# A change to a kernel

A Trainium2 kernel in Tile for eight cores. Each change is traced through the code before it is run; then its result is given, and at the end why.

## The inputs

From the reference program:

~~~python
kernel_name = 'mk_adj_ffn_d1_adj_r2_2343b5'
~~~

The reference program's inputs, by name, type and shape, before any split over the cores:

~~~text
x: bfloat16 [2048, 512]
adj: bfloat16 [2048, 2048]
L0_gnn_W: bfloat16 [8, 512, 64]
L0_gnn_a1: bfloat16 [8, 64]
L0_gnn_a2: bfloat16 [8, 64]
L0_gnn_W1: bfloat16 [256, 512]
L0_gnn_b1: bfloat16 [256]
L0_gnn_W2: bfloat16 [128, 256]
L0_gnn_b2: bfloat16 [128]
L0_gnn_W3: bfloat16 [256, 128]
L0_gnn_b3: bfloat16 [256]
L0_gnn_W4: bfloat16 [512, 256]
L0_gnn_b4: bfloat16 [512]
L0_ffn_gate_W: bfloat16 [512, 8]
L0_ffn_gate_b: bfloat16 [8]
L0_ffn_expert_W: bfloat16 [8, 512, 512]
L0_ffn_expert_b: bfloat16 [8, 512]
~~~

## The kernel

This version passes the check below.

~~~python
import numpy as np
import ml_dtypes
from concourse import mybir
from concourse.replica_groups import get_cc_xor_peer_info
BF = mybir.dt.bfloat16
F32 = mybir.dt.float32
ALU = mybir.AluOpType
AF = mybir.ActivationFunctionType
AX = mybir.AxisListType
ENG = mybir.EngineType
GROUPS = [list(range(8))]
N, F, H, D = 2048, 512, 8, 64
R = 256
def input_shard_spec():
    rows = ("core_a", "core_b", "hbm")
    return {"x": (rows, None), "adj": (rows, None)}
NOSYNC = mybir.DependencyClass.NoSync
SYNC = mybir.DependencyClass.Sync
def after(tc, inst, dep, why):
    tc.add_manual_dep(inst.ins, dep.ins.name, mybir.DependencyInfo(SYNC, mybir.DependencyReason.DATA), reason=why)
def plan(order, split, nb, dl, x0=3.0, x1=5.7, act0=2.5, dve0=0.4, pool0=3.0):
    n = len(order)
    eng = dict(A=act0, V=dve0, P=pool0, T=-0.6)
    ev = []
    nxt = 0
    nB = 0
    half = 2 if split else 1
    rl = 1.01 if split else 1.86
    zfree = [0.0] * half
    zready = []
    relud = {}
    masks = []
    mains = []
    Es = []
    left_z = []
    xt = {j: (x0 if i < n // 2 else x1) for i, j in enumerate(order)}
    ndone = 0
    t = -0.6
    DT = 0.02
    end = 0
    curC = None
    while ndone < n or Es:
        if eng['A'] <= t and zready and zready[0][0] <= t:
            _, j, p = zready.pop(0)
            ev.append((t, 'relu', j, p))
            eng['A'] = t + rl
            zfree[p] = t + rl + 0.15
            relud[j] = relud.get(j, 0) + 1
            if relud[j] == half:
                masks.append((t + rl + 0.1, j))
        if eng['P'] <= t and t < dl and masks and min(masks)[0] <= t:
            m = min(masks); masks.remove(m)
            ev.append((t, 'mask', m[1], 'p'))
            eng['P'] = t + 4.05
            mains.append((max(t + 4.2, xt[m[1]]), m[1]))
        if eng['V'] <= t:
            r = [m for m in masks if m[0] <= t]
            pool_soon = t < dl and eng['P'] <= t + 0.6
            if r and not (pool_soon and len(r) == 1 and nxt < n and n - nxt > nb - nB):
                m = min(r); masks.remove(m)
                ev.append((t, 'mask', m[1], 'v'))
                eng['V'] = t + 1.15
                mains.append((max(t + 1.3, xt[m[1]]), m[1]))
            elif nxt < n and n - nxt > nb - nB:
                j = order[nxt]; nxt += 1
                ev.append((t, 'ts', j, None))
                eng['V'] = t + (2.8 if len(ev) == 0 else 1.6)
                masks.append((t + 1.6, j))
        if eng['T'] <= t:
            if not left_z and nB < nb and nxt < n:
                if zfree[0] <= t:
                    j = order[nxt]; nxt += 1; nB += 1
                    left_z = [(j, p) for p in range(half)]
                    Es.append((xt[j], j))
            if left_z and zfree[left_z[0][1]] <= t:
                j, p = left_z.pop(0)
                ev.append((t, 'z', j, p))
                eng['T'] = t + 0.48
                zready.append((t + 0.48, j, p))
                zfree[p] = 1e9
            else:
                rm = [m for m in mains if m[0] <= t]
                re = [m for m in Es if m[0] <= t]
                if rm:
                    m = min(rm); mains.remove(m)
                    ev.append((t, 'main', m[1], None))
                    eng['T'] = t + 0.54
                    ndone += 1
                    end = t + 0.54
                elif re:
                    m = min(re); Es.remove(m)
                    ev.append((t, 'E', m[1], None))
                    eng['T'] = t + 0.54
                    end = t + 0.54
                elif t > x0 and ndone < n - 1:
                    ev.append((t, 'W', None, None))
                    eng['T'] = t + 0.14
        t += DT
        if t > 60: return ev, 99
    return ev, end
def kernel(tc, ins, outs):
    nc = tc.nc
    with tc.manual_schedule(), tc.sbuf_pool(name="sb", bufs=1) as sb:
        body(tc, nc, ins, outs[0], sb)
def body(tc, nc, ins, out, sb):
    with tc.psum_pool(name="ps", bufs=1) as ps:
        with tc.sbuf_pool(name="fr", bufs=1) as fr:
            env = front(tc, nc, ins, sb, fr, ps)
            attention(tc, nc, sb, env, ps)
    rest(tc, nc, out, sb, env)
def front(tc, nc, ins, sb, fr, ps):
    V, A, P, T = nc.vector, nc.scalar, nc.gpsimd, nc.tensor
    def load(name, shape, src, eng=None, dt=BF, pool=None):
        t = (pool or sb).tile(shape, dt, name=name)
        (eng or nc.sync).dma_start(out=t[:], in_=src)
        return t
    x = sb.tile([128, 2, F], BF, name="x")
    nc.sync.dma_start(out=x[:, 0], in_=ins["x"][0:128])
    nc.scalar.dma_start(out=x[:, 1], in_=ins["x"][128:256])
    W = load("W", [128, H, 4, D], ins["L0_gnn_W"].rearrange("h (p k) d -> p h k d", p=128), A, pool=fr)
    ident_d = nc.inline_tensor(np.eye(128).astype(ml_dtypes.bfloat16), name="ident_c")
    ident = load("ident", [128, 128], ident_d[:])
    a2 = load("a2", [128, H, D], ins["L0_gnn_a2"][:, :].unsqueeze(0).broadcast_to([128, H, D]), pool=fr)
    a1 = load("a1", [128, H, D], ins["L0_gnn_a1"][:, :].unsqueeze(0).broadcast_to([128, H, D]), pool=fr)
    adj = load("adj", [128, 2, N], ins["adj"].rearrange("(t p) j -> p t j", p=128), pool=fr)
    W1 = load("W1", [128, 2, 512], ins["L0_gnn_W1"].rearrange("(t p) f -> p t f", p=128))
    W2 = load("W2", [128, 256], ins["L0_gnn_W2"][:, :])
    W3 = load("W3", [128, 2, 128], ins["L0_gnn_W3"].rearrange("(t p) f -> p t f", p=128))
    W4 = load("W4", [128, 4, 256], ins["L0_gnn_W4"].rearrange("(t p) f -> p t f", p=128))
    b4 = load("b4", [128, F], ins["L0_gnn_b4"][:].unsqueeze(0).broadcast_to([128, F]))
    bcol = sb.tile([128, 5], BF, name="bcol")
    nc.sync.dma_start(out=bcol[:, 0:2], in_=ins["L0_gnn_b1"].rearrange("(t p) -> p t", p=128))
    nc.sync.dma_start(out=bcol[:, 2:3], in_=ins["L0_gnn_b2"].rearrange("(t p) -> p t", p=128))
    nc.sync.dma_start(out=bcol[:, 3:5], in_=ins["L0_gnn_b3"].rearrange("(t p) -> p t", p=128))
    bcf = sb.tile([128, 5], F32, name="bcf")
    gW = load("gW", [128, 4, 8], ins["L0_ffn_gate_W"].rearrange("(p k) e -> p k e", p=128))
    gb = load("gb", [1, 8], ins["L0_ffn_gate_b"][:].unsqueeze(0))
    eb = load("eb", [8, F], ins["L0_ffn_expert_b"][:, :])
    tri_d = nc.inline_tensor(np.broadcast_to(np.tril(np.ones((8, 8)), -1), (128, 8, 8)).astype(np.float32).copy(), name="tri_c")
    tri = load("tri", [128, 8, 8], tri_d[:], dt=F32)
    fin = [sb.tile([128, 8, n], BF, name=f"fin{n}_{i}") for i, n in enumerate((F, F // 2, F // 2))]
    hf = sb.tile([128, 2], F32, name="hf")
    V.memset(hf[:], -0.5)
    neg1 = sb.tile([128, 1], F32, name="neg1")
    V.memset(neg1[:], -1.0)
    ones1 = sb.tile([1, 128], BF, name="ones1")
    V.memset(ones1[:], 1.0)
    ones128 = sb.tile([128, 128], BF, name="ones128")
    V.memset(ones128[:], 1.0)
    zeros128 = fr.tile([128, 128], BF, name="zeros128")
    V.memset(zeros128[:], 0.0)
    ones512 = fr.tile([128, 512], BF, name="ones512")
    V.memset(ones512[:], 1.0)
    wpad = sb.tile([128, 2, 2, 128], BF, name="wpad")
    V.memset(wpad[:], 0.0)
    gpad = fr.tile([128, 16, 128], BF, name="gpad")
    V.memset(gpad[:], 0.0)
    P.memset(fin[1][:], 0.0)
    P.memset(fin[2][:], 0.0)
    xc = sb.tile([128, 2, F], BF, name="xc")
    st = sb.tile([128, 2, 6], F32, name="l1st")
    mv = sb.tile([128, 2, 2], F32, name="l1mv")
    rs = sb.tile([128, 2], F32, name="l1rs")
    xcT = sb.tile([128, 4, R], BF, name="xcT")
    adjT = sb.tile([128, 16, R], BF, name="adjT")
    W1T = sb.tile([128, 4, 256], BF, name="W1T")
    W2T = sb.tile([128, 2, 128], BF, name="W2T")
    W3T = sb.tile([128, 256], BF, name="W3T")
    W4T = sb.tile([128, 2, 512], BF, name="W4T")
    whb = fr.tile([128, 2, H, D], BF, name="whb")
    dsr = sb.tile([128, 2, 2, 8], F32, name="dsr")
    dss = sb.tile([128, 2, 2, 8], F32, name="dss")
    ed = sb.tile([128, 2, 8], F32, name="ed")
    edr = sb.tile([128, 2, 8], F32, name="edr")
    g = sb.tile([128, 16], F32, name="g")
    X = [sb.tile([128, H, D + 1], BF, name=f"X{t}") for t in range(2)]
    Xa = [sb.tile([128, 8, H, D + 1], BF, name=f"Xa{t}") for t in range(2)]
    ga = sb.tile([128, 8, 16], F32, name="ga")
    wz = sb.tile([128, 512], BF, name="wz")
    gT = sb.tile([128, 16, 128], BF, name="gT")
    wb = sb.tile([128, H, R], BF, name="wb")
    xb = sb.tile([128, 2, F], F32, name="xb")
    xcv = xc[:].rearrange("p t (f k) -> p t f k", k=4)
    def tposes(jobs, dst, copy):
        pt = ps.tile([128, 1024], BF, name="B", bufs=4)[:, 0:len(jobs) * 128]
        for q, src in enumerate(jobs):
            T.transpose(pt[:, q * 128:(q + 1) * 128], src, ident[:])
        copy(out=dst, in_=pt)
    order = [2 * r + t for t in range(2) for r in range(8)]
    def group(gg):
        pt = ps.tile([128, 4, R], BF, name="B", bufs=4)
        for q in range(4):
            j = order[4 * gg + q]
            for it in range(2):
                T.transpose(pt[:, q, it * 128:(it + 1) * 128], adj[:, it, j * 128:(j + 1) * 128], ident[:])
        return pt
    def group_out(gg, pt):
        j = order[4 * gg]
        V.tensor_scalar(out=adjT[:, j:j + 7:2], in0=pt[:], scalar1=0.0, scalar2=None, op0=ALU.is_gt)
    def keep_warm(tile, n):
        for _ in range(n):
            T.matmul(tile, ones128[:], ones512[:], start=True, stop=True)
    warm = ps.tile([128, 2, 512], F32, name="A", bufs=2)[:, 0]
    keep_warm(warm, 6)
    for t in range(2):
        V.bn_stats(out=st[:, t], in_=x[:, t])
        V.bn_aggr(out=mv[:, t], in_=st[:, t])
        V.tensor_scalar(out=xc[:, t], in0=x[:, t], scalar1=mv[:, t, 0:1], scalar2=None, op0=ALU.subtract)
        tposes([xcv[:, t, :, k] for k in range(4)], xcT[:, :, t * 128:(t + 1) * 128], A.copy)
        keep_warm(warm, 1 + t)
    V.tensor_scalar(out=rs[:], in0=mv[:, :, 1], scalar1=1e-5, scalar2=None, op0=ALU.add)
    P.tensor_tensor(out=rs[:], in0=rs[:], in1=hf[:, 0:2], op=ALU.pow)
    for t in range(2):
        m = ps.tile([128, 2, 512], F32, name="A", bufs=2)[:, 0].rearrange("p (h d) -> p h d", d=D)
        for k in range(4):
            T.matmul(m, xcT[:, k, t * 128:(t + 1) * 128], W[:, :, k], start=(k == 0), stop=(k == 3))
        A.copy(out=whb[:, t], in_=m)
    adjp = [group(gg) for gg in range(4)]
    prod = fr.tile([128, 2, 2, H, D], BF, name="prod")
    for t in range(2):
        P.tensor_tensor(out=prod[:, t, 1], in0=whb[:, t], in1=a1[:], op=ALU.mult)
    P.memset(fin[0][:], 0.0)
    for t in range(2):
        V.tensor_tensor(out=prod[:, t, 0], in0=whb[:, t], in1=a2[:], op=ALU.mult)
        V.tensor_reduce(out=dsr[:, t, 0], in_=prod[:, t, 0], axis=AX.X, op=ALU.add)
    for t in range(2):
        V.tensor_scalar(out=dss[:, t, 0], in0=dsr[:, t, 0], scalar1=rs[:, t:t + 1], scalar2=None, op0=ALU.mult)
    for t in range(2):
        V.tensor_reduce(out=dsr[:, t, 1], in_=prod[:, t, 1], axis=AX.X, op=ALU.add)
    for t in range(2):
        V.tensor_scalar(out=dss[:, t, 1], in0=dsr[:, t, 1], scalar1=rs[:, t:t + 1], scalar2=None, op0=ALU.mult)
    A.activation(out=g[:].rearrange("p (t h) -> p t h", t=2), in_=dss[:, :, 0], func=AF.Exp, scale=-0.8)
    A.activation(out=ed[:], in_=dss[:, :, 0], func=AF.Exp)
    wv = wpad[:].rearrange("p t u (q c) -> p t u q c", c=32)
    for u in range(2):
        A.activation(out=wv[:, :, u, :, u], in_=dss[:, :, 1, u:8:2], func=AF.Exp, scale=-0.8)
    wzt = ps.tile([128, 2, 512], F32, name="A", bufs=2)
    keep_warm(wzt[:, 1], 5)
    pt = wzt[:, 0].bitcast(BF)[:, 0:512]
    for q, (u, t) in enumerate([(0, 0), (0, 1), (1, 0), (1, 1)]):
        T.transpose(pt[:, q * 128:(q + 1) * 128], wpad[:, t, u], ident[:])
    A.copy(out=wz[:], in_=pt)
    def scaled(t):
        V.tensor_scalar(out=edr[:, t], in0=ed[:, t], scalar1=rs[:, t:t + 1], scalar2=None, op0=ALU.mult)
        V.tensor_copy(out=X[t][:, :, D], in_=ed[:, t])
        V.tensor_tensor(out=X[t][:, :, 0:D], in0=whb[:, t], in1=edr[:, t].unsqueeze(2).broadcast_to([128, H, D]), op=ALU.mult)
    scaled(0)
    group_out(0, adjp[0])
    cc_cm = tc.collective(replica_groups=GROUPS, shared_outs=[Xa[0][:], ga[:], Xa[1][:]], sems=3)
    cc = cc_cm.__enter__()
    ig = cc.remote_dma_broadcast_einops(ga[:], g[:], remote_sem=cc.sems[1], repeat="R p f -> S p R f")
    i0 = cc.remote_dma_broadcast_einops(Xa[0][:].rearrange("p r h d -> p r (h d)"), X[0][:].rearrange("p h d -> p (h d)"),
                                        remote_sem=cc.sems[0], repeat="R p f -> S p R f")
    cc.wait_inc(cc.sems[1], ig, acquire=[ga[:]])
    for t in range(2):
        A.copy(out=gpad[:].rearrange("p (t r) (q c) -> p t r q c", t=2, c=32)[:, t, :, :, 0:2],
               in_=ga[:].rearrange("p r (t q c) -> p t r q c", t=2, q=4)[:, t])
    pw = [ps.tile([128, 2, 512], F32, name="A", bufs=2) for q in range(2)]
    for q in range(4):
        T.matmul(pw[q // 2][:, q % 2], ones128[32 * q:32 * q + 32], wz[32 * q:32 * q + 32], start=True, stop=True)
    for q in range(2):
        A.copy(out=wb[:, 4 * q:4 * q + 4].rearrange("p h i -> p (h i)"), in_=pw[q][:].rearrange("p a b -> p (a b)"))
    scaled(1)
    i1 = cc.remote_dma_broadcast_einops(Xa[1][:].rearrange("p r h d -> p r (h d)"), X[1][:].rearrange("p h d -> p (h d)"),
                                        remote_sem=cc.sems[2], repeat="R p f -> S p R f")
    trig = cc.last_trigger
    cc.wait_inc(cc.sems[0], i0, acquire=[Xa[0][:]])
    cc.wait_inc(cc.sems[2], i1, acquire=[Xa[1][:]])
    cc_cm.__exit__(None, None, None)
    eW = sb.tile([128, 8, 4, F], BF, name="eW")
    for e in range(8):
        d = nc.sync.dma_start(out=eW[:, e], in_=ins["L0_ffn_expert_W"][e].rearrange("(p k) f -> p k f", p=128))
        after(tc, d, trig, "exchange first")
    group_out(1, adjp[1])
    for u in range(2):
        tposes([gpad[:, 8 * u + q] for q in range(8)], gT[:, 8 * u:8 * u + 8], A.copy)
    P.tensor_copy(out=bcf[:], in_=bcol[:])
    for t in range(2):
        P.tensor_tensor(out=xb[:, t], in0=x[:, t], in1=b4[:], op=ALU.add)
    return dict(locals())
def attention(tc, nc, sb, env, ps):
    V, A, P, T = nc.vector, nc.scalar, nc.gpsimd, nc.tensor
    (fin, hf, neg1, ones1, order, ident, adjT, W1, W2, W3, W4, W1T, W2T, W3T, W4T, Xa, ga, wz, gT, wb, xb, bcol, bcf, gW, gb, eb, tri, eW) = (env[k] for k in (
        "fin hf neg1 ones1 order ident adjT W1 W2 W3 W4 W1T W2T W3T W4T Xa ga wz gT wb xb bcol bcf gW gb eb tri eW").split())
    enc = sb.tile([128, 2, H, D], BF, name="enc")
    with tc.sbuf_pool(name="at", bufs=1) as at:
        ev, _ = plan(order, True, 9, 25)
        M, PP, Z = {}, {}, {}
        po = [[ps.tile([128, 512], F32, name="B", bufs=4) for b in range(2)] for it in range(2)]
        for _ in range(4):
            T.matmul(po[0][0][:], env["zeros128"][:], env["ones512"][:], start=True, stop=True, skip_group_check=True)
        group_out, adjp, first_ts = env["group_out"], env["adjp"], True
        started = set()
        left = {(it, b): sum(1 for e in ev if e[1] in ("main", "E")) for it in range(2) for b in range(2)}
        def acc(it, b, lhsT, rhs, c0, c1, last):
            if (it, b) not in started:
                started.add((it, b))
                T.matmul(po[it][b][:], env["zeros128"][:], env["ones512"][:], start=True, stop=False, skip_group_check=True)
            T.matmul(po[it][b][:, c0:c1], lhsT, rhs, start=False, stop=last, skip_group_check=True)
        for _, what, j, eng in ev:
            r, t = (j // 2, j % 2) if j is not None else (0, 0)
            if what == "z":
                Z[j, eng] = ps.tile([128, 2, 512], F32, name="A", bufs=2)
                for u in range(2):
                    q = 2 * eng + u
                    T.matmul(Z[j, eng][:, u], gT[32 * q:32 * q + 32, t * 8 + r], wz[32 * q:32 * q + 32], start=True, stop=True)
            elif what == "relu":
                if eng == 0:
                    M[j] = at.tile([128, H, R], BF, name="M", bufs=4)
                A.activation(out=M[j][:, 4 * eng:4 * eng + 4].rearrange("p h i -> p (h i)"), in_=Z[j, eng][:].rearrange("p q i -> p (q i)"),
                             func=AF.Relu, bias=neg1[:])
            elif what == "ts":
                M[j] = at.tile([128, H, R], BF, name="M", bufs=4)
                for h in range(H):
                    V.tensor_scalar(out=M[j][:, h], in0=wb[:, h], scalar1=ga[:, r, t * 8 + h:t * 8 + h + 1], scalar2=1.0,
                                    op0=ALU.mult, op1=ALU.max)
                if first_ts:
                    first_ts = False
                    group_out(2, adjp[2])
                    group_out(3, adjp[3])
            elif what == "mask":
                PP[j] = at.tile([128, H, R], BF, name="P", bufs=5)
                (P if eng == "p" else V).tensor_tensor(out=PP[j][:], in0=M[j][:], in1=adjT[:, j].unsqueeze(1).broadcast_to([128, H, R]), op=ALU.mult)
            elif what == "W":
                acc(0, 0, env["zeros128"][:], env["ones512"][:, 0:260], 0, 260, False)
            elif what == "E":
                for it in range(2):
                    for b in range(2):
                        left[it, b] -= 1
                        acc(it, b, adjT[:, j, it * 128:(it + 1) * 128], Xa[t][:, r, 4 * b:4 * b + 4], 0, 260, left[it, b] == 0)
            elif what == "main":
                for it in range(2):
                    for h in range(H):
                        b = h // 4
                        if h % 4 == 0:
                            left[it, b] -= 1
                        acc(it, b, PP[j][:, h, it * 128:(it + 1) * 128], Xa[t][:, r, h], (h % 4) * 65, (h % 4) * 65 + 65, left[it, b] == 0 and h % 4 == 3)
        HN = []
        for it in range(2):
            pov = [po[it][b][:, 0:260].rearrange("p (h d) -> p h d", d=65) for b in range(2)]
            rc = at.tile([128, 2, 4], F32, name="rc", bufs=2)
            for b in range(2):
                V.reciprocal(out=rc[:, b], in_=pov[b][:, :, 64])
            hn = at.tile([128, 2, 4, D], BF, name="hn", bufs=2)
            hm = at.tile([128, 2, 4, D], BF, name="hm", bufs=2)
            for b in range(2):
                V.tensor_tensor(out=hn[:, b], in0=pov[b][:, :, 0:64], in1=rc[:, b].unsqueeze(2).broadcast_to([128, 4, D]), op=ALU.mult)
            A.activation(out=hm[:], in_=hn[:], func=AF.Exp)
            HN.append((hn, hm))
        for it in range(2):
            hn, hm = HN[it]
            V.tensor_scalar(out=hm[:], in0=hm[:], scalar1=1.0, scalar2=-1.0, op0=ALU.min, op1=ALU.add)
            V.tensor_tensor(out=enc[:, it].rearrange("p (b h) d -> p b h d", b=2), in0=hm[:], in1=hn[:], op=ALU.max)
    env["enc"] = enc
def rest(tc, nc, out, sb, env):
    V, A, P, T = nc.vector, nc.scalar, nc.gpsimd, nc.tensor
    (fin, hf, neg1, ones1, order, ident, adjT, W1, W2, W3, W4, W1T, W2T, W3T, W4T, Xa, ga, wz, gT, wb, xb, bcol, bcf, gW, gb, eb, tri, eW) = (env[k] for k in (
        "fin hf neg1 ones1 order ident adjT W1 W2 W3 W4 W1T W2T W3T W4T Xa ga wz gT wb xb bcol bcf gW gb eb tri eW").split())
    enc = env["enc"]
    encT = sb.tile([128, 4, R], BF, name="encT")
    ev = enc[:].rearrange("p t h d -> p t (h d)")
    h1 = sb.tile([128, 2, R], BF, name="h1")
    h2 = sb.tile([128, R], BF, name="h2")
    h3 = sb.tile([128, 2, R], BF, name="h3")
    x1 = sb.tile([128, 2, F], F32, name="x1")
    xm = sb.tile([128, 2, F], BF, name="xm")
    xmv = xm[:].rearrange("p t (f k) -> p t f k", k=4)
    xmT = sb.tile([128, 4, R], BF, name="xmT")
    st2 = sb.tile([128, 2, 6], F32, name="l2st")
    mv2 = sb.tile([128, 2, 2], F32, name="l2mv")
    rs2 = sb.tile([128, 2], F32, name="l2rs")
    cb = sb.tile([128, 2, 8], F32, name="cb")
    cT = sb.tile([8, 2, 128], BF, name="cT")
    fo = sb.tile([128, 2, F], BF, name="fo")
    TS = [slice(0, 128), slice(128, 256)]
    with tc.psum_pool(name="ps2", bufs=1) as ps:
        wmt = ps.tile([128, 512], F32, name="wm")
        def keep_warm(n):
            for _ in range(n):
                T.matmul(wmt[:], ident[:], eW[:, 0, 0], start=True, stop=True)
        pbig = lambda: ps.tile([128, F], F32, name="pm", bufs=4)
        ptile = lambda: ps.tile([128, 8, 128], BF, name="pt", bufs=2)[:, 0:4]
        def wtr(jobs, dst):
            pt = ps.tile([128, 8, 128], BF, name="pt", bufs=2)[:].rearrange("p a b -> p (a b)")
            for q, src in enumerate(jobs):
                T.transpose(pt[:, q * 128:(q + 1) * 128], src, ident[:])
            A.copy(out=dst, in_=pt[:, 0:128 * len(jobs)])
        def s_tr(t):
            pt = ptile()
            for k in range(4):
                T.transpose(pt[:, k], ev[:, t, k * 128:(k + 1) * 128], ident[:])
            V.tensor_copy(out=encT[:, :, TS[t]], in_=pt)
        def s_1(t):
            pm = pbig()
            for m in range(2):
                for k in range(4):
                    T.matmul(pm[:, TS[m]], W1T[:, k, m * 128:(m + 1) * 128], encT[:, k, TS[t]], start=(k == 0), stop=(k == 3))
            A.activation(out=h1[:, 0, TS[t]], in_=pm[:, TS[0]], func=AF.Relu, bias=bcol[:, 0:1])
            V.tensor_scalar(out=h1[:, 1, TS[t]], in0=pm[:, TS[1]], scalar1=bcf[:, 1:2], scalar2=0.0, op0=ALU.add, op1=ALU.max)
        def s_2(t):
            pm = pbig()
            for k in range(2):
                T.matmul(pm[:, 0:128], W2T[:, k], h1[:, k, TS[t]], start=(k == 0), stop=(k == 1))
            A.activation(out=h2[:, TS[t]], in_=pm[:, 0:128], func=AF.Relu, bias=bcol[:, 2:3])
        def s_3(t):
            pm = pbig()
            for m in range(2):
                T.matmul(pm[:, TS[m]], W3T[:, m * 128:(m + 1) * 128], h2[:, TS[t]], start=True, stop=True)
            A.activation(out=h3[:, 0, TS[t]], in_=pm[:, TS[0]], func=AF.Relu, bias=bcol[:, 3:4])
            V.tensor_scalar(out=h3[:, 1, TS[t]], in0=pm[:, TS[1]], scalar1=bcf[:, 4:5], scalar2=0.0, op0=ALU.add, op1=ALU.max)
        def s_4(t):
            pm = pbig()
            for k in range(2):
                T.matmul(pm[:], h3[:, k, TS[t]], W4T[:, k], start=(k == 0), stop=(k == 1))
            V.tensor_tensor(out=x1[:, t], in0=pm[:], in1=xb[:, t], op=ALU.add)
        def s_bn(t):
            V.bn_stats(out=st2[:, t], in_=x1[:, t])
        def s_rs(t):
            V.bn_aggr(out=mv2[:, t], in_=st2[:, t])
            V.tensor_scalar(out=rs2[:, t:t + 1], in0=mv2[:, t, 1:2], scalar1=1e-5, scalar2=None, op0=ALU.add)
            P.tensor_tensor(out=rs2[:, t:t + 1], in0=rs2[:, t:t + 1], in1=hf[:, 0:1], op=ALU.pow)
        def s_xm(t):
            V.tensor_scalar(out=xm[:, t], in0=x1[:, t], scalar1=mv2[:, t, 0:1], scalar2=rs2[:, t:t + 1],
                            op0=ALU.subtract, op1=ALU.mult)
        def s_xt(t):
            pt = ptile()
            for k in range(4):
                T.transpose(pt[:, k], xmv[:, t, :, k], ident[:])
            A.copy(out=xmT[:, :, TS[t]], in_=pt)
        PG = {}
        pgm = ps.tile([128, 16], F32, name="pg")
        def s_g(t):
            PG[t] = pgm[:, 8 * t:8 * t + 8]
            T.matmul(PG[t], ones1[:], gb[:], start=True, stop=False)
            for k in range(4):
                T.matmul(PG[t], xmT[:, k, TS[t]], gW[:, k], start=False, stop=(k == 3))
        def small(name, shape):
            return sb.tile(shape, F32, name=name, bufs=2)
        CBB = {}
        def s_g2(t):
            sc = small("sc", [128, 8])
            V.tensor_scalar(out=sc[:], in0=PG[t], scalar1=1e-4, scalar2=None, op0=ALU.max)
            yield
            mx = small("mx", [128, 1])
            V.tensor_reduce(out=mx[:], in_=sc[:], axis=AX.X, op=ALU.max)
            yield
            sh = small("sh", [128, 8])
            sm = small("sm", [128, 1])
            V.tensor_scalar(out=sh[:], in0=sc[:], scalar1=mx[:], scalar2=None, op0=ALU.subtract)
            yield
            A.activation(out=sh[:], in_=sh[:], func=AF.Exp, accum_out=sm[:])
            gt = small("gt", [128, 8, 8])
            ge = small("ge", [128, 8, 8])
            other = sc[:].unsqueeze(1).broadcast_to([128, 8, 8])
            me = sc[:].unsqueeze(2).broadcast_to([128, 8, 8])
            V.tensor_tensor(out=ge[:], in0=other, in1=me, op=ALU.is_ge)
            yield
            V.tensor_tensor(out=gt[:], in0=other, in1=me, op=ALU.is_gt)
            yield
            V.tensor_tensor(out=ge[:], in0=ge[:], in1=tri[:], op=ALU.mult)
            yield
            V.tensor_tensor(out=gt[:], in0=gt[:], in1=ge[:], op=ALU.max)
            yield
            rk = small("rk", [128, 8])
            V.tensor_reduce(out=rk[:], in_=gt[:], axis=AX.X, op=ALU.add)
            yield
            V.reciprocal(out=sm[:], in_=sm[:])
            yield
            pr = small("pr", [128, 8])
            V.tensor_scalar(out=pr[:], in0=sh[:], scalar1=sm[:], scalar2=0.1, op0=ALU.mult, op1=ALU.max)
            yield
            tt = small("tt", [128, 1])
            cu = small("cu", [128, 8])
            V.scalar_tensor_tensor(out=cu[:], in0=rk[:], scalar=1.5, in1=pr[:], op0=ALU.is_lt, op1=ALU.mult)
            yield
            V.tensor_reduce(out=tt[:], in_=cu[:], axis=AX.X, op=ALU.add)
            yield
            V.reciprocal(out=tt[:], in_=tt[:])
            yield
            V.tensor_scalar(out=cb[:, t], in0=cu[:], scalar1=tt[:], scalar2=0.5, op0=ALU.mult, op1=ALU.mult)
            yield
            cbb = sb.tile([128, 8], BF, name="cbb", bufs=2)
            V.tensor_copy(out=cbb[:], in_=cb[:, t])
            yield
            CBB[t] = cbb
        def s_g3(t):
            pc = ps.tile([128, 8, 128], BF, name="pt", bufs=2)[0:8, 0]
            T.transpose(pc, CBB[t][:], ident[:])
            V.tensor_copy(out=cT[:, t], in_=pc)
        ACC = {}
        def expert_mm(t, e, cs=slice(0, F)):
            pm = pbig()[:, 0:cs.stop - cs.start]
            for k in range(4):
                T.matmul(pm, xmT[:, k, TS[t]], eW[:, e, k, cs], start=(k == 0), stop=(k == 3))
            return pm
        def expert_acc(t, e, pm, cs=slice(0, F), chain=0, last=False):
            n = cs.stop - cs.start
            key = (t, cs.start, chain)
            dst = fo[:, t, cs] if last else sb.tile([128, F], F32, name=f"acc{chain}", bufs=3)[:, 0:n]
            if key in ACC:
                V.scalar_tensor_tensor(out=dst, in0=pm, scalar=cb[:, t, e:e + 1], in1=ACC[key], op0=ALU.mult, op1=ALU.add)
            else:
                V.tensor_scalar(out=dst, in0=pm, scalar1=cb[:, t, e:e + 1], scalar2=None, op0=ALU.mult)
            ACC[key] = dst
        def bias_mm(t, cs=slice(0, F)):
            pm = pbig()[:, 0:cs.stop - cs.start]
            T.matmul(pm, cT[:, t], eb[:, cs], start=True, stop=True)
            ACC[t, cs.start, 0] = sb.tile([128, F], F32, name="acc0", bufs=3)[:, 0:cs.stop - cs.start]
            V.tensor_tensor(out=ACC[t, cs.start, 0], in0=pm, in1=x1[:, t, cs], op=ALU.add)
        def send(cc, i, t, cs, dst):
            for arm in tc.SwitchCoreId([ENG.Pool], n=128):
                r = arm.logical % 8
                if r != 0:
                    pi = get_cc_xor_peer_info(arm.logical, r)
                    cc.remote_dma(dst[:, r], fo[:, t, cs], remote_sem=cc.sems[i],
                                  pid=pi.peer_pid, routing_id=pi.peer_routing_id, dma_engine_mask=pi.peer_dma_mask)
                else:
                    if i == 0:
                        cc.wait_entry_barrier(synchronizes=[f[:] for f in fin])
                    tot = sum(bin(get_cc_xor_peer_info(arm.logical + q, q).peer_dma_mask).count("1") for q in range(1, 8))
                    cc.wait_inc(cc.sems[i], tot, acquire=[dst[:]])
            ov = out.rearrange("(r t p) f -> p t r f", p=128, t=2)
            nc.sync.dma_start(out=ov[:, t, 0, cs], in_=fo[:, t, cs])
            nc.sync.dma_start(out=ov[:, t, 1:8, cs], in_=dst[:, 1:8])
        wtr([W1[:, m, k * 128:(k + 1) * 128] for k in range(4) for m in range(2)], W1T[:])
        wtr([W2[:, k * 128:(k + 1) * 128] for k in range(2)], W2T[:])
        wtr([W3[:, m] for m in range(2)], W3T[:])
        wtr([W4[:, m, k * 128:(k + 1) * 128] for k in range(2) for m in range(4)], W4T[:])
        keep_warm(4)
        for f in (s_tr, s_1, s_2, s_3):
            for t in range(2):
                f(t)
                keep_warm(1)
        s_4(0)
        s_bn(0)
        keep_warm(3)
        s_4(1)
        keep_warm(8)
        s_rs(0)
        s_bn(1)
        s_xm(0)
        s_xt(0)
        s_rs(1)
        s_g(0)
        p0 = [expert_mm(0, 0)]
        s_xm(1)
        g0 = s_g2(0)
        for _ in g0:
            pass
        p0 += [expert_mm(0, 1)]
        s_xt(1)
        s_g(1)
        p0 += [expert_mm(0, 2)]
        s_g3(0)
        bias_mm(0)
        g1 = s_g2(1)
        for e in range(8):
            expert_acc(0, e, p0[e], last=(e == 7))
            if e + 3 < 8:
                p0.append(expert_mm(0, e + 3))
            for _ in range(4):
                next(g1, None)
            if e == 6:
                s_g3(1)
        halves = [slice(0, 256), slice(256, 512)]
        with tc.collective(replica_groups=GROUPS, shared_outs=[f[:] for f in fin], sems=3) as cc:
            send(cc, 0, 0, slice(0, F), fin[0])
            for c, cs in enumerate(halves):
                bias_mm(1, cs)
                for e in range(8):
                    expert_acc(1, e, expert_mm(1, e, cs), cs, chain=e % 2)
                V.tensor_tensor(out=fo[:, 1, cs], in0=ACC[1, cs.start, 0], in1=ACC[1, cs.start, 1], op=ALU.add)
                send(cc, 1 + c, 1, cs, fin[1 + c])
~~~

## The check

Each version is built for the chip and then run in the instruction-level simulator with its race detector on. The run must end, and the outputs must be finite and agree with the reference within bounds. A version can fail by a data race, a semaphore race, a deadlock, NaN or inf, wrong values, a read of memory that it has not written, or a refusal by the build. The simulator fills memory that was never written with NaN and refuses most reads of bytes that still belong to an earlier tile. Tile gives a tile its slot at its first write; tiles of one tag take their slots in the order in which the code first writes them, while other ready work may be reordered; a deadlock over slots is found when the kernel is built. The race detector takes semaphore waits and drains, with what follows from them, as order. Queue order serves between TensorE's matmuls and transposes, except in the row-tile case below; on another engine it does not order a compute instruction's write after an earlier compute instruction's read, whatever the distance. It also counts as data races, when nothing orders them, two engines on one PSUM bank and 32-partition quadrant, reads included; two matmuls from different row tiles of one tiling mode into one bank and quadrant; and two Pool instructions in which different Q7 cores both read or both write the same 16 partitions, the cores being counted from each operand's start partition. A wait on an engine's compute instruction covers its earlier compute instructions. Most reads of SBUF or PSUM bytes last written under another tensor's name are refused, padding included.

## Change 1, to the kernel above

~~~diff
--- before.py
+++ after.py
@@ -64,7 +64,7 @@
             elif nxt < n and n - nxt > nb - nB:
                 j = order[nxt]; nxt += 1
                 ev.append((t, 'ts', j, None))
-                eng['V'] = t + (2.8 if len(ev) == 0 else 1.6)
+                eng['V'] = t + 1.6
                 masks.append((t + 1.6, j))
         if eng['T'] <= t:
             if not left_z and nB < nb and nxt < n:
@@ -164,8 +164,7 @@
     xcT = sb.tile([128, 4, R], BF, name="xcT")
     adjT = sb.tile([128, 16, R], BF, name="adjT")
     W1T = sb.tile([128, 4, 256], BF, name="W1T")
-    W2T = sb.tile([128, 2, 128], BF, name="W2T")
-    W3T = sb.tile([128, 256], BF, name="W3T")
+    W23T = sb.tile([128, 4, 128], BF, name="W23T")
     W4T = sb.tile([128, 2, 512], BF, name="W4T")
     whb = fr.tile([128, 2, H, D], BF, name="whb")
     dsr = sb.tile([128, 2, 2, 8], F32, name="dsr")
@@ -235,7 +234,10 @@
     for u in range(2):
         A.activation(out=wv[:, :, u, :, u], in_=dss[:, :, 1, u:8:2], func=AF.Exp, scale=-0.8)
     wzt = ps.tile([128, 2, 512], F32, name="A", bufs=2)
-    keep_warm(wzt[:, 1], 5)
+    keep_warm(wzt[:, 1], 2)
+    wt = wzt[:, 1].bitcast(BF)
+    for q, src in enumerate([W2[:, 0:128], W2[:, 128:256], W3[:, 0], W3[:, 1]]):
+        T.transpose(wt[:, q * 128:(q + 1) * 128], src, ident[:])
     pt = wzt[:, 0].bitcast(BF)[:, 0:512]
     for q, (u, t) in enumerate([(0, 0), (0, 1), (1, 0), (1, 1)]):
         T.transpose(pt[:, q * 128:(q + 1) * 128], wpad[:, t, u], ident[:])
@@ -271,17 +273,22 @@
     for e in range(8):
         d = nc.sync.dma_start(out=eW[:, e], in_=ins["L0_ffn_expert_W"][e].rearrange("(p k) f -> p k f", p=128))
         after(tc, d, trig, "exchange first")
+    V.tensor_copy(out=W23T[:].rearrange("p a b -> p (a b)"), in_=wt[:, 0:512])
     group_out(1, adjp[1])
+    group_out(2, adjp[2])
+    group_out(3, adjp[3])
     for u in range(2):
         tposes([gpad[:, 8 * u + q] for q in range(8)], gT[:, 8 * u:8 * u + 8], A.copy)
+    tposes([W1[:, m, k * 128:(k + 1) * 128] for k in range(4) for m in range(2)], W1T[:].rearrange("p k m -> p (k m)"), V.tensor_copy)
+    tposes([W4[:, m, k * 128:(k + 1) * 128] for k in range(2) for m in range(4)], W4T[:].rearrange("p k m -> p (k m)"), V.tensor_copy)
     P.tensor_copy(out=bcf[:], in_=bcol[:])
     for t in range(2):
         P.tensor_tensor(out=xb[:, t], in0=x[:, t], in1=b4[:], op=ALU.add)
     return dict(locals())
 def attention(tc, nc, sb, env, ps):
     V, A, P, T = nc.vector, nc.scalar, nc.gpsimd, nc.tensor
-    (fin, hf, neg1, ones1, order, ident, adjT, W1, W2, W3, W4, W1T, W2T, W3T, W4T, Xa, ga, wz, gT, wb, xb, bcol, bcf, gW, gb, eb, tri, eW) = (env[k] for k in (
-        "fin hf neg1 ones1 order ident adjT W1 W2 W3 W4 W1T W2T W3T W4T Xa ga wz gT wb xb bcol bcf gW gb eb tri eW").split())
+    (fin, hf, neg1, ones1, order, ident, adjT, W1, W2, W3, W4, W1T, W23T, W4T, Xa, ga, wz, gT, wb, xb, bcol, bcf, gW, gb, eb, tri, eW) = (env[k] for k in (
+        "fin hf neg1 ones1 order ident adjT W1 W2 W3 W4 W1T W23T W4T Xa ga wz gT wb xb bcol bcf gW gb eb tri eW").split())
     enc = sb.tile([128, 2, H, D], BF, name="enc")
     with tc.sbuf_pool(name="at", bufs=1) as at:
         ev, _ = plan(order, True, 9, 25)
@@ -289,7 +296,6 @@
         po = [[ps.tile([128, 512], F32, name="B", bufs=4) for b in range(2)] for it in range(2)]
         for _ in range(4):
             T.matmul(po[0][0][:], env["zeros128"][:], env["ones512"][:], start=True, stop=True, skip_group_check=True)
-        group_out, adjp, first_ts = env["group_out"], env["adjp"], True
         started = set()
         left = {(it, b): sum(1 for e in ev if e[1] in ("main", "E")) for it in range(2) for b in range(2)}
         def acc(it, b, lhsT, rhs, c0, c1, last):
@@ -314,10 +320,6 @@
                 for h in range(H):
                     V.tensor_scalar(out=M[j][:, h], in0=wb[:, h], scalar1=ga[:, r, t * 8 + h:t * 8 + h + 1], scalar2=1.0,
                                     op0=ALU.mult, op1=ALU.max)
-                if first_ts:
-                    first_ts = False
-                    group_out(2, adjp[2])
-                    group_out(3, adjp[3])
             elif what == "mask":
                 PP[j] = at.tile([128, H, R], BF, name="P", bufs=5)
                 (P if eng == "p" else V).tensor_tensor(out=PP[j][:], in0=M[j][:], in1=adjT[:, j].unsqueeze(1).broadcast_to([128, H, R]), op=ALU.mult)
@@ -350,12 +352,14 @@
         for it in range(2):
             hn, hm = HN[it]
             V.tensor_scalar(out=hm[:], in0=hm[:], scalar1=1.0, scalar2=-1.0, op0=ALU.min, op1=ALU.add)
+        for it in range(2):
+            hn, hm = HN[it]
             V.tensor_tensor(out=enc[:, it].rearrange("p (b h) d -> p b h d", b=2), in0=hm[:], in1=hn[:], op=ALU.max)
     env["enc"] = enc
 def rest(tc, nc, out, sb, env):
     V, A, P, T = nc.vector, nc.scalar, nc.gpsimd, nc.tensor
-    (fin, hf, neg1, ones1, order, ident, adjT, W1, W2, W3, W4, W1T, W2T, W3T, W4T, Xa, ga, wz, gT, wb, xb, bcol, bcf, gW, gb, eb, tri, eW) = (env[k] for k in (
-        "fin hf neg1 ones1 order ident adjT W1 W2 W3 W4 W1T W2T W3T W4T Xa ga wz gT wb xb bcol bcf gW gb eb tri eW").split())
+    (fin, hf, neg1, ones1, order, ident, adjT, W1, W2, W3, W4, W1T, W23T, W4T, Xa, ga, wz, gT, wb, xb, bcol, bcf, gW, gb, eb, tri, eW) = (env[k] for k in (
+        "fin hf neg1 ones1 order ident adjT W1 W2 W3 W4 W1T W23T W4T Xa ga wz gT wb xb bcol bcf gW gb eb tri eW").split())
     enc = env["enc"]
     encT = sb.tile([128, 4, R], BF, name="encT")
     ev = enc[:].rearrange("p t h d -> p t (h d)")
@@ -374,22 +378,17 @@
     fo = sb.tile([128, 2, F], BF, name="fo")
     TS = [slice(0, 128), slice(128, 256)]
     with tc.psum_pool(name="ps2", bufs=1) as ps:
-        wmt = ps.tile([128, 512], F32, name="wm")
+        pgm = ps.tile([128, 512], F32, name="pg")
         def keep_warm(n):
             for _ in range(n):
-                T.matmul(wmt[:], ident[:], eW[:, 0, 0], start=True, stop=True)
-        pbig = lambda: ps.tile([128, F], F32, name="pm", bufs=4)
+                T.matmul(pgm[:], ident[:], eW[:, 0, 0], start=True, stop=True)
+        pbig = lambda: ps.tile([128, F], F32, name="pm", bufs=5)
         ptile = lambda: ps.tile([128, 8, 128], BF, name="pt", bufs=2)[:, 0:4]
-        def wtr(jobs, dst):
-            pt = ps.tile([128, 8, 128], BF, name="pt", bufs=2)[:].rearrange("p a b -> p (a b)")
-            for q, src in enumerate(jobs):
-                T.transpose(pt[:, q * 128:(q + 1) * 128], src, ident[:])
-            A.copy(out=dst, in_=pt[:, 0:128 * len(jobs)])
         def s_tr(t):
             pt = ptile()
             for k in range(4):
                 T.transpose(pt[:, k], ev[:, t, k * 128:(k + 1) * 128], ident[:])
-            V.tensor_copy(out=encT[:, :, TS[t]], in_=pt)
+            A.copy(out=encT[:, :, TS[t]], in_=pt)
         def s_1(t):
             pm = pbig()
             for m in range(2):
@@ -400,12 +399,12 @@
         def s_2(t):
             pm = pbig()
             for k in range(2):
-                T.matmul(pm[:, 0:128], W2T[:, k], h1[:, k, TS[t]], start=(k == 0), stop=(k == 1))
+                T.matmul(pm[:, 0:128], W23T[:, k], h1[:, k, TS[t]], start=(k == 0), stop=(k == 1))
             A.activation(out=h2[:, TS[t]], in_=pm[:, 0:128], func=AF.Relu, bias=bcol[:, 2:3])
         def s_3(t):
             pm = pbig()
             for m in range(2):
-                T.matmul(pm[:, TS[m]], W3T[:, m * 128:(m + 1) * 128], h2[:, TS[t]], start=True, stop=True)
+                T.matmul(pm[:, TS[m]], W23T[:, 2 + m], h2[:, TS[t]], start=True, stop=True)
             A.activation(out=h3[:, 0, TS[t]], in_=pm[:, TS[0]], func=AF.Relu, bias=bcol[:, 3:4])
             V.tensor_scalar(out=h3[:, 1, TS[t]], in0=pm[:, TS[1]], scalar1=bcf[:, 4:5], scalar2=0.0, op0=ALU.add, op1=ALU.max)
         def s_4(t):
@@ -428,7 +427,6 @@
                 T.transpose(pt[:, k], xmv[:, t, :, k], ident[:])
             A.copy(out=xmT[:, :, TS[t]], in_=pt)
         PG = {}
-        pgm = ps.tile([128, 16], F32, name="pg")
         def s_g(t):
             PG[t] = pgm[:, 8 * t:8 * t + 8]
             T.matmul(PG[t], ones1[:], gb[:], start=True, stop=False)
@@ -487,26 +485,17 @@
             pc = ps.tile([128, 8, 128], BF, name="pt", bufs=2)[0:8, 0]
             T.transpose(pc, CBB[t][:], ident[:])
             V.tensor_copy(out=cT[:, t], in_=pc)
-        ACC = {}
         def expert_mm(t, e, cs=slice(0, F)):
             pm = pbig()[:, 0:cs.stop - cs.start]
             for k in range(4):
                 T.matmul(pm, xmT[:, k, TS[t]], eW[:, e, k, cs], start=(k == 0), stop=(k == 3))
             return pm
-        def expert_acc(t, e, pm, cs=slice(0, F), chain=0, last=False):
-            n = cs.stop - cs.start
-            key = (t, cs.start, chain)
-            dst = fo[:, t, cs] if last else sb.tile([128, F], F32, name=f"acc{chain}", bufs=3)[:, 0:n]
-            if key in ACC:
-                V.scalar_tensor_tensor(out=dst, in0=pm, scalar=cb[:, t, e:e + 1], in1=ACC[key], op0=ALU.mult, op1=ALU.add)
-            else:
-                V.tensor_scalar(out=dst, in0=pm, scalar1=cb[:, t, e:e + 1], scalar2=None, op0=ALU.mult)
-            ACC[key] = dst
-        def bias_mm(t, cs=slice(0, F)):
+        def tmp(name, n):
+            return sb.tile([128, F], F32, name=name, bufs=3)[:, 0:n]
+        def bias_mm(t, cs):
             pm = pbig()[:, 0:cs.stop - cs.start]
             T.matmul(pm, cT[:, t], eb[:, cs], start=True, stop=True)
-            ACC[t, cs.start, 0] = sb.tile([128, F], F32, name="acc0", bufs=3)[:, 0:cs.stop - cs.start]
-            V.tensor_tensor(out=ACC[t, cs.start, 0], in0=pm, in1=x1[:, t, cs], op=ALU.add)
+            return pm
         def send(cc, i, t, cs, dst):
             for arm in tc.SwitchCoreId([ENG.Pool], n=128):
                 r = arm.logical % 8
@@ -522,52 +511,75 @@
             ov = out.rearrange("(r t p) f -> p t r f", p=128, t=2)
             nc.sync.dma_start(out=ov[:, t, 0, cs], in_=fo[:, t, cs])
             nc.sync.dma_start(out=ov[:, t, 1:8, cs], in_=dst[:, 1:8])
-        wtr([W1[:, m, k * 128:(k + 1) * 128] for k in range(4) for m in range(2)], W1T[:])
-        wtr([W2[:, k * 128:(k + 1) * 128] for k in range(2)], W2T[:])
-        wtr([W3[:, m] for m in range(2)], W3T[:])
-        wtr([W4[:, m, k * 128:(k + 1) * 128] for k in range(2) for m in range(4)], W4T[:])
-        keep_warm(4)
+        keep_warm(6)
         for f in (s_tr, s_1, s_2, s_3):
             for t in range(2):
                 f(t)
                 keep_warm(1)
         s_4(0)
         s_bn(0)
-        keep_warm(3)
+        keep_warm(2)
         s_4(1)
-        keep_warm(8)
+        keep_warm(7)
         s_rs(0)
         s_bn(1)
         s_xm(0)
         s_xt(0)
         s_rs(1)
+        keep_warm(1)
         s_g(0)
-        p0 = [expert_mm(0, 0)]
         s_xm(1)
-        g0 = s_g2(0)
-        for _ in g0:
+        for _ in s_g2(0):
             pass
-        p0 += [expert_mm(0, 1)]
+        g1 = s_g2(1)
+        def more(n):
+            for _ in range(n):
+                next(g1, None)
+        pm0 = {e: expert_mm(0, e) for e in (0, 1)}
         s_xt(1)
         s_g(1)
-        p0 += [expert_mm(0, 2)]
         s_g3(0)
-        bias_mm(0)
-        g1 = s_g2(1)
-        for e in range(8):
-            expert_acc(0, e, p0[e], last=(e == 7))
-            if e + 3 < 8:
-                p0.append(expert_mm(0, e + 3))
-            for _ in range(4):
-                next(g1, None)
-            if e == 6:
-                s_g3(1)
+        pm0.update({e: expert_mm(0, e) for e in (2, 3)})
         halves = [slice(0, 256), slice(256, 512)]
+        full = slice(0, F)
+        def tile_out(t, cs, pms, mid, pool):
+            n = cs.stop - cs.start
+            acc, side = x1[:, t, cs], None
+            sides = []
+            for e in range(8):
+                if e not in pms:
+                    pms[e] = expert_mm(t, e, cs)
+                if e == 7:
+                    for sd in sides:
+                        nx = tmp("acc", n)
+                        V.tensor_tensor(out=nx, in0=acc, in1=sd, op=ALU.add)
+                        acc = nx
+                if e in (1, 3, 5):
+                    sd = tmp("side", n)
+                    A.activation(out=sd, in_=pms[e], func=AF.Copy, scale=cb[:, t, e:e + 1])
+                    if sides and pool:
+                        nx = tmp("sacc", n)
+                        P.tensor_tensor(out=nx, in0=sides[0], in1=sd, op=ALU.add)
+                        sides = [nx]
+                    else:
+                        sides.append(sd)
+                else:
+                    dst = fo[:, t, cs] if e == 7 else tmp("acc", n)
+                    V.scalar_tensor_tensor(out=dst, in0=pms[e], scalar=cb[:, t, e:e + 1], in1=acc, op0=ALU.mult, op1=ALU.add)
+                    acc = dst
+                    if e == 2:
+                        pb = bias_mm(t, cs)
+                        nx = tmp("acc", n)
+                        V.tensor_tensor(out=nx, in0=pb, in1=acc, op=ALU.add)
+                        acc = nx
+                if not pool and e in (3, 5):
+                    nx = tmp("acc", n)
+                    V.tensor_tensor(out=nx, in0=acc, in1=sides.pop(0), op=ALU.add)
+                    acc = nx
+                mid(e)
+        tile_out(0, full, pm0, lambda e: (more(4), s_g3(1) if e == 6 else None), True)
         with tc.collective(replica_groups=GROUPS, shared_outs=[f[:] for f in fin], sems=3) as cc:
             send(cc, 0, 0, slice(0, F), fin[0])
             for c, cs in enumerate(halves):
-                bias_mm(1, cs)
-                for e in range(8):
-                    expert_acc(1, e, expert_mm(1, e, cs), cs, chain=e % 2)
-                V.tensor_tensor(out=fo[:, 1, cs], in0=ACC[1, cs.start, 0], in1=ACC[1, cs.start, 1], op=ALU.add)
+                tile_out(1, cs, {}, lambda e: None, c == 0)
                 send(cc, 1 + c, 1, cs, fin[1 + c])
~~~

### Trace

1. Diff inventory.
 - `plan`: the first `ts` charge becomes 1.6.
 - `front`: `W2T` and `W3T` merge into `W23T` [128,4,128]. Four transposes go into `wzt[:, 1]` (tag "A"), with `keep_warm` cut to 2.
 - After the exchange: a V copy to `W23T`, `group_out(2)` and `group_out(3)` moved here, and two new "B" tiles for W1 and W4.
 - `attention`: `first_ts` removed, names changed, last loop split.
 - `rest`: `wm` merged into `pg` (now 512 wide), `pm` bufs 5, `wtr` removed, `encT` copied by A.
 - Experts: `tile_out` with tags "acc", "side", "sacc", A scaled copies and Pool adds.

2. `plan`. The old line tested `len(ev) == 0` after `ev.append`, so the length was at least 1 and 1.6 was always taken. The event list is identical.

3. Values in `W23T`. Transposes 0 and 1 take `W2[:, 0:128]` and `W2[:, 128:256]`; 2 and 3 take `W3[:, 0]` and `W3[:, 1]`. `s_2` reads `W23T[:, k]` and `s_3` reads `W23T[:, 2 + m]`, matching the old columns. `wt` is 512 fp32 viewed as 1024 bf16, of which 0:512 is written and copied. The transposes are dense and even, so each element lands at its own address by the PSUM page of the Trainium skill.

4. Bank use in `wzt`. T puts two warm matmuls and then the transposes in bank 1; `pt` is in bank 0. A reads bank 0 and V reads bank 1, so A and V never share a bank. Warm matmuls before the transposes are in TensorE order.

5. Does the late reader of `wzt` make a slot cycle? In `front`, tag "A" in first-write order is `warm`, m(0), m(1), `wzt`, `pw[0]`, `pw[1]`, with two slots. `warm` takes s0, m(0) s1, m(1) s0, `wzt` s1, `pw[0]` s0, and `pw[1]` takes s1 if that is released first. So the q=2 matmul may wait for `V.tensor_copy(out=W23T...)`, which the code writes later. V's queue before that copy holds `scaled(0)`, `group_out(0)` and `scaled(1)`. `scaled(1)` reads `ed`, `rs` and `whb` and writes `edr` and `X[1]`; none needs `pw` or `wb`. The copy's inputs are transposes that T has ahead of `pw`. The graph is acyclic provided V's later copy may be placed ahead of T's matmul, which the stated slot rule allows as other ready work. How strictly `manual_schedule` follows code order across engines is not printed; this stays a risk.

6. Tag "B". `adjp[0..3]` hold all four slots. V runs `group_out(0)` to `group_out(3)`, and none depends on later "B" tiles. The two gT tiles, W1 and W4 then take the slots as they free, released by A and V copies. The four `po` tiles follow. W1 has 8 jobs of 128, giving 1024 bf16, exactly one bank. With k outer and m inner, the destination `p (k m)` matches `W1T[:, k, m * 128...]`. W4 has k 0..1 and m 0..3, giving `W4T[:, k]` as 512 columns. Both agree.

7. `adjT` readers. All four `group_out` calls now precede every mask and `E` in the code, so every slab has its writer. The split of the `hm` loop leaves `hn` and `hm` at two live buffers each with bufs=2.

8. PSUM in `rest`: `pg` 1 + `pm` 5 + `pt` 2 = 8 banks. `keep_warm` writes `pgm`, and the last such call is `keep_warm(1)` before `s_g(0)`, so no warm matmul destroys logits. `s_g(1)` has `start=True`, clearing the bank's bits but not group 0's data, and group 0 is already closed. V's read of `PG[0]` and T's write of `PG[1]` share a bank in one tile, and Tile serializes that pair.

9. Generator. `s_g2` has 15 yields, so `CBB[1]` is set on the 16th `next`. `more(4)` after e=0,1,2,3 makes 16, and `s_g3(1)` runs at e=6. `s_g(1)` precedes the first step of `g1`. `bias_mm(1, cs)` comes after `cT[:, 1]` is written.

10. `tile_out` with `pool` true. e=0: acc = pm0·c0 + x1. e=1: side1. e=2: the acc step, then the bias is added. e=3: side3, and Pool forms sacc = side1+side3. e=4: acc. e=5: side5 and a second sacc. e=6: acc. e=7: the sacc is added, then `fo` is written. Each expert, the bias and `x1` count once. With `pool` false, e=3 pops side1, e=5 pops side3 and e=7 adds side5; also complete.

11. Slots. "acc" keeps at most two live of three, "side" two of three, "sacc" two. In `pm`, experts 0 to 3 are live; at e=2 the bias takes the fifth or a freed slot, and e=4 takes a released one. No tile waits on its own consumer.

12. Operands. `A.activation(func=AF.Copy, scale=cb[...])` reads PSUM, with a [128,1] fp32 scale, and writes SBUF; the ScalarE page of the Trainium skill allows pointer scales. The V adds have at most one PSUM tensor input each. The Pool adds touch SBUF only and start at partition 0.

13. Pool inside the collective. For c=0 the Pool adds may queue behind `send(cc, 0, ...)`'s `wait_inc`. That wait needs only the peers' first send, which each core issues before any later add. No circular wait among cores.

14. SBUF, in padded bytes.
 - `sb` through `enc`: 113248.
 - `fr`: 25856. `at`: 16384 + 20480 + 64 + 2048 + 2048 = 41024.
 - Peak before `rest`: 180128.
 - `rest` tiles: 15552 + 1600 + 9 × 2048 = 35584.

 If every `sb` tile were reserved while `fr` and `at` live, the sum is 215712 against 212992, over by 2720 (limit and excess approximate); before the change it was 209568. But `rest` runs after both inner pools close, and slots come at first write. Live then: 113248 + 35584 = 148832, which fits. Whether the builder reserves `sb` whole is not shown.

15. Weighing. No wrong value, race or unwritten read was found. The riskiest new access is the late V read of `wzt[:, 1]`, which may hold the slot of `pw[1]`, closed by V's queue ahead of the copy containing nothing that needs `pw`. Remaining doubts are strict code-order slotting (D) and whole-pool reservation (H). The forecast is that it passes.

Verdict before the run: it passes the check (chance of passing: 62 in 100).

### Result

The version was refused by the build.

~~~text
ValueError: Not enough space for pool "at" with 40.0625 kb per partition, max_allocated=0 in MemoryType.SB. There was 37.25 kb per partition left
Pool allocated at kernel.py:328
~~~

## Trying a fix

Step 14 already found this: `sb` is reserved whole beside `fr` and `at`. Pool "at" needs 40.0625 kb and 37.25 kb were left, a shortage of 2880 bytes. Tags "side" and "sacc" have two live tiles at most, so two slots each return 4096 bytes.

~~~diff
--- before.py
+++ after.py
@@ -492,5 +492,5 @@
             return pm
         def tmp(name, n):
-            return sb.tile([128, F], F32, name=name, bufs=3)[:, 0:n]
+            return sb.tile([128, F], F32, name=name, bufs=3 if name == "acc" else 2)[:, 0:n]
         def bias_mm(t, cs):
             pm = pbig()[:, 0:cs.stop - cs.start]
~~~

The free space becomes 41.25 kb against 40.0625 kb. With two slots, each new "side" or "sacc" tile waits only for adds that the code writes earlier, so no slot cycle arises. Hidden so far is whether the schedule accepts the matmul into `pw[1]`, which may wait for the later `V.tensor_copy` that releases `wzt`. The order of the vector queue favours it, but the build has not yet shown it. Chance of passing: 77 in 100.

The patched version passed the check.

The run confirms that giving back the two third slots, 4096 bytes against a shortage of 2880, is enough, and that the late copy out of `wzt` builds. Step 14 had not found the whole reservation, as the try says: it had only worked out the sum for that case. The patch cures the fault for the check; the patched version was not run on a chip. It gives up one buffer in "side" and one in "sacc". By liveness "acc" could also do with two slots, untested.

## Why change 1 failed

The rule comes from the message read with the code's sums: an outer pool is charged for all its tiles, those that only `rest` writes included, while inner pools are open. Before the change the temporaries were "acc0" and "acc1", 6 × 2048 = 12288 bytes, which left a margin of 3264. `tmp` makes that 9 × 2048 = 18432, a growth of 6144.

On a chip. The build refuses this version, so no program exists and nothing reaches a chip.

The trace in hindsight. Step 14 computed "215712 against 212992, over by 2720", then set it aside with "But `rest` runs after both inner pools close, and slots come at first write." When a tile receives a slot within its pool was taken to govern how much space the pool itself holds; nothing tested that.

The code showed "sb" opened in `kernel` around everything, with "fr" and "at" nested inside it, while `tmp` and `small` took tiles from `sb`. The same sum for the passing kernel, 209568, fits only narrowly, so a growth of 6144 deserved to weigh in the verdict. Step 15 left it as a mere doubt and ranked the `wzt` slot order as the riskiest point.

The sums of step 14 come within 160 bytes of the message; nothing printed accounts for the rest. The slot doubt of step 5 is not borne out: the patched version keeps those lines and passes. Step 13 reaches a harmless end from a false premise: `cc.wait_inc`, called here with its defaults, only announces a count and holds no engine, so the Pool adds cannot queue behind it; this core's later accesses to `dst` do wait.

To carry over. When a change adds tags or buffers to an outer pool, add that pool's whole size, late tiles included, to every inner pool open at the same time; in this build the first write of a late tile did not postpone its space.
